# A change to a kernel

A Trainium2 kernel in raw Bass. Each change is traced through the code before it is run; then its result is given, and at the end why.

## The inputs

From the reference program:

~~~python
kernel_name = 'mk_adj_preln_d1_adj_512_03c6d8'
_drawn_inputs = setup_inputs
def setup_inputs(seed: int = 0):
    np.random.seed(seed)
    _w = jnp.asarray
    def _rec_inputs():
        import jax
        import jax.numpy as jnp
        _gk = jax.random.key(seed)
        x = 7.34e-05 + 1 * jax.random.normal(jax.random.fold_in(_gk, 1), (16, 1024, 512), jnp.float32)
        _w = (1.0 + jnp.arange(1024, dtype=jnp.float32)) ** -0.5
        _w = _w / _w.mean()
        _pij = jnp.clip(0.015625 * _w[:, None] * _w[None, :], 0.0, 1.0)
        _a = jax.random.uniform(jax.random.fold_in(_gk, 2), (1024, 1024)) < _pij
        _a = jnp.logical_or(_a, jnp.swapaxes(_a, -1, -2))
        _a = jnp.logical_or(_a, jnp.eye(1024, dtype=bool))
        _af = _a.astype(jnp.float32)
        adj = _af
        return x, adj
    x, adj = _rec_inputs()
    def _L0_gnn_setup():
        import jax, jax.numpy as jnp
        import numpy as np
        B, N, D, H = (16, 1025, 512, 8)
        LN_EPS = 1e-05
        def _make_mask(key, n):
            n_proto = n - 1
            adj = jax.random.bernoulli(key, 0.03, (n_proto, n_proto)).astype(jnp.float32)
            adj = jnp.clip(adj + adj.T + jnp.eye(n_proto, dtype=jnp.float32), 0.0, 1.0)
            mask = jnp.zeros((n, n), dtype=jnp.float32)
            mask = mask.at[0, :].set(1.0).at[:, 0].set(1.0)
            mask = mask.at[1:, 1:].set(adj)
            return mask
        key = jax.random.key(seed)
        ks = jax.random.split(key, 7)
        s = 1.0 / np.sqrt(D)
        return {'x': jax.random.normal(ks[0], (B, N, D), dtype=jnp.float32), 'w_qkv': jax.random.uniform(ks[1], (D, 3 * D), dtype=jnp.float32, minval=-s, maxval=s), 'w_proj': jax.random.uniform(ks[2], (D, D), dtype=jnp.float32, minval=-s, maxval=s), 'b_proj': jnp.zeros((D,), dtype=jnp.float32), 'ln_gamma': jnp.ones((D,), dtype=jnp.float32), 'ln_beta': jnp.zeros((D,), dtype=jnp.float32), 'attn_mask': _make_mask(ks[3], N)}
    _L0_gnn_all = _L0_gnn_setup()
    _L0_gnn_in = {k: v for k, v in _L0_gnn_all.items() if k in ('w_qkv', 'w_proj', 'b_proj', 'ln_gamma', 'ln_beta', )}
    del _L0_gnn_all
    return {
        "x": x,
        "adj": adj,
        "L0_gnn_w_qkv": _L0_gnn_in["w_qkv"],
        "L0_gnn_w_proj": _L0_gnn_in["w_proj"],
        "L0_gnn_b_proj": _L0_gnn_in["b_proj"],
        "L0_gnn_ln_gamma": _L0_gnn_in["ln_gamma"],
        "L0_gnn_ln_beta": _L0_gnn_in["ln_beta"],
    }
def setup_inputs(seed=0):
    import zlib
    import numpy as np
    out = dict(_drawn_inputs(seed))
    spreads = {'L0_gnn_b_proj': (0.0, 0.1), 'L0_gnn_ln_gamma': (1.0, 0.2), 'L0_gnn_ln_beta': (0.0, 0.1)}
    factors = {}
    for name, (base, spread) in spreads.items():
        noise = np.random.default_rng([zlib.crc32(name.encode()), seed]).standard_normal(out[name].shape)
        drawn = base * np.exp(spread * noise) if base else spread * noise
        out[name] = jnp.asarray(drawn.astype(out[name].dtype))
    for name, factor in factors.items():
        out[name] = (out[name] * factor).astype(out[name].dtype)
    return out
~~~

## The kernel

This version passes the check below. Parts that the changes do not touch are left out, as marked.

~~~python
# ... lines 1 to 3 stand in the diff
from concourse import mybir
P = 128
B, N, D = 16, 1024, 512
HEADS = 8
HD = D // HEADS
TILES = N // P
KT = D // P
PAIRS = HEADS // 2
CHUNKS = TILES // 2
SLOTS = PAIRS * TILES
# ... lines 14 to 17 left out
F16 = mybir.dt.float16
# ... lines 19 to 28 left out
H_SCALE_LOG2 = 8
W_TOP_LOG2 = 13
ATT_LOG2 = -8
OUT_OF_PSUM = 2.0 ** (ATT_LOG2 - H_SCALE_LOG2)
P_SCALE = 2.0 ** 14
# ... lines 34 to 40 stand in the diff
    (("qk", 3, 1), 0), (("qk", 3, 2), 0), (("qk", 3, 3), 0), (("v", 0, 0), 1),
    (("v", 0, 1), 1), (("qk", 0, 0), 1), (("qk", 0, 1), 1), (("v", 0, 2), 1),
    (("qk", 0, 2), 1), (("v", 0, 3), 1), (("proj", 0), 0), (("proj", 1), 0),
# ... lines 44 to 57 stand in the diff
    unit, of = SLOT[s]
# ... lines 59 to 71 stand in the diff
    with ExitStack() as ctx:
        def sb(name, shape, dt):
            return ctx.enter_context(nc.sbuf_tensor(name, shape, dt))
        def psum(name, shape, dt):
            return ctx.enter_context(nc.psum_tensor(name, shape, dt))
        def sem(name):
            return ctx.enter_context(nc.semaphore(name))
# ... lines 79 to 86 left out
        ident = sb("ident", [P, P], F32)
        ht = sb("ht", [P, 2, KT, N], F16)
        ht_hi, ht_lo = ht[:, 0], ht[:, 1]
        q_hi = sb("q_hi", [P, 2, N], F16)
        q_lo = sb("q_lo", [P, 2, N], F16)
        k_hi = sb("k_hi", [P, 2, N], F16)
        k_lo = sb("k_lo", [P, 2, N], F16)
# ... lines 94 to 108 stand in the diff
        inv_b = sb("inv_b", [P, 2, 2 * P], F32)
        o_f = sb("o_f", [P, 2, 2 * P], F32)
# ... lines 111 to 120 left out
        x_next = w_stage[:].rearrange("p k n -> p (k n)")[:, 0:TILES * D].rearrange("p (t n) -> p t n", t=TILES)
        h_rows = [h_first[:], *(x_next[:, t, :].bitcast(F16) for t in range(TILES - 1))]
        probs = (probs_even[:], w_stage[:].rearrange("p k n -> p (k n)")[:, TILES * D:].rearrange("p (h n) -> p h n", h=2))
# ... lines 124 to 130 left out
        clamped_bits = sb("clamped_bits", [P, 2], I32)
        w_scale = sb("w_scale", [P, 2], I32)
# ... lines 133 to 139 stand in the diff
        ps_o = psum("ps_o", [P, 2 * P], F32)
        ps_f = psum("ps_f", [P, HALF], F32)
        spare = [ps_f[:], *(ps_t[:, half].rearrange("p a n -> p (a n)") for half in range(2))]
        late = {2: ps_f[:], 3: ps_s[:, 0, 0:HALF], 4: ps_s[:, 0, HALF:N], 5: ps_s[:, 1, 0:HALF], 6: ps_s[:, 1, HALF:N],
# ... lines 144 to 149 left out
        adj_loaded = [sem(f"adj_loaded{half}") for half in range(2)]
        x_next_loaded = [sem(f"x_next_loaded{half}") for half in range(2)]
# ... lines 152 to 157 left out
        consts_ready = sem("consts_ready")
# ... lines 159 to 161 left out
        w_max_ready = sem("w_max_ready")
        scale_ready = sem("scale_ready")
        w_high = sem("w_high")
        w_ready = sem("w_ready")
# ... lines 166 to 172 stand in the diff
        inv_out = sem("inv_out")
        inv_back = [sem(f"inv_back{c}") for c in range(2)]
        transposed = sem("transposed")
        pt_high = sem("pt_high")
        pt_ready = sem("pt_ready")
        heads_ready = sem("heads_ready")
# ... lines 179 to 181 left out
        done = {k: sem(f"{k}_done") for k in ("ht", "qk", "v", "proj")}
# ... lines 183 to 193 left out
        h_turned = [sem(f"h_turned{t}") for t in range(TILES)]
# ... lines 195 to 200 left out
        x_plus_beta = sem("x_plus_beta")
        x_plus_o = sem("x_plus_o")
# ... lines 203 to 206 left out
        def count(unit, b):
            if unit[0] in ("proj", "ht"):
                return b * TILES + unit[1] + 1
            if unit[0] == "qk":
                return (b * PAIRS + unit[1]) * 4 + unit[2] + 1
            return (b * 2 + unit[1]) * 4 + unit[2] + 1
        def since(eng, signal, n):
            if isinstance(n, int) and n <= 0:
                return
            eng.wait_ge(signal, n)
# ... lines 217 to 226 left out
        def run(batch):
            for b in range(B):
# ... lines 229 to 238 stand in the diff
                    sp.wait_ge(out_stored[r], 16 * stores(b, t - RING))
                elif b == 0:
                    sp.wait_ge(done["ht"], t + 1)
                else:
                    sp.wait_ge(out_stored[r], 16 * stores(b - 1, t + RING))
                sp.dma_start(xt[:, r, :], x_tiles[b * TILES + t]).then_inc(x_loaded[r], 16)
            def store(b, t):
                r = t % RING
                sp.wait_ge(out_ready, b * TILES + t + 1)
                sp.dma_start(out_tiles[b * TILES + t], xt[:, r, :]).then_inc(out_stored[r], 16)
            def turn_rows(b, t):
                sp.wait_ge(done["v"], count(("v", 1, 3), b - 1))
                sp.wait_ge(done["qk"], count(("qk", PAIRS - 1, 1 if t < TILES // 2 else 3), b - 1))
                sp.wait_ge(h_split, (b - 1) * TILES + t + 1)
# ... lines 253 to 258 stand in the diff
                sp.dma_start(inv_rows[n % 2].rearrange("r (block q) -> block r q", q=BLOCK),
                             inv_turned[:, n % 2, :]).then_inc(inv_out, 16)
            def spread_sums(n):
                sp.wait_ge(inv_out, 16 * (n + 1))
                rows = inv_rows[n % 2].rearrange("(h s) q -> h (s q)", s=2)
                since(sp, o_scaled, n - 1)
                for h in range(2):
                    sp.dma_start(inv_b[h * HD:(h + 1) * HD, n % 2, :],
                                 rows[h:h + 1, :].broadcast_to([HD, 2 * P])).then_inc(inv_back[n % 2], 16)
            def batch(b, first, last):
# ... lines 269 to 294 stand in the diff
            for k in range(KT):
                sp.dma_start(w_stage[:, k, :], w_rows[k]).then_inc(w_loaded[k], 16)
            sp.dma_start(x_first, x[0].rearrange("(t p) d -> p t d", p=P)[:, RING:TILES, :]).then_inc(x_first_loaded, 16)
            adj_rows = adj.rearrange("(t p) n -> p t n", p=P)
            for half in range(2):
                if half == 1:
                    sp.dma_start(wo_stage, w_proj.rearrange("(k p) n -> p k n", p=P)).then_inc(w_out_loaded, 16)
                tiles = slice(half * TILES // 2, (half + 1) * TILES // 2)
                sp.dma_start(adj_stage[:, tiles, :], adj_rows[:, tiles, :]).then_inc(adj_loaded[half], 16)
            for row, tile, signal in ((b_proj, bias_b, bias_loaded), (gamma, gamma_b, gamma_loaded),
# ... lines 305 to 311 stand in the diff
                sp.dma_start(out_tiles[(B - 1) * TILES + t], x_next[:, t, :]).then_inc(out_stored[t % RING], 16)
            for r in range(RING):
                sp.wait_ge(out_stored[r], 16 * stores(B - 1, RING + r))
        @block.tensor
        def _(pe):
            def scores(b, s):
                w, j = s // TILES, s % TILES
                a, rows = w % 2, slice(j * P, (j + 1) * P)
                if j == 0:
                    pe.wait_ge(read["qk"], (b * PAIRS + w) * 4 + 3)
                if j == TILES // 2:
                    pe.wait_ge(read["qk"], (b * PAIRS + w) * 4 + 4)
                since(pe, exp_ready, 2 * (b * SLOTS + s))
                for n in range(2):
                    keys = slice(n * HALF, (n + 1) * HALF)
                    for i, (q, k) in enumerate(((q_lo, k_hi), (q_hi, k_lo), (q_hi, k_hi))):
                        for h in range(2):
                            part = slice(h * HD, (h + 1) * HD)
# ... lines 330 to 349 stand in the diff
                    for ve, pe_ in ((1, 0), (0, 1), (0, 0)):
# ... lines 351 to 357 stand in the diff
            def values_of(b, s, first):
                part = (s + 1) % 2
# ... lines 360 to 364 left out
            def split_matmuls(dst, stationary, moving, tiles):
                for k in tiles:
                    for sa, mo in ((0, 1), (1, 0), (0, 0)):
                        last = nc.tensor.matmul(dst, stationary(k, sa), moving(k, mo), start=(k == 0 and mo == 1),
# ... lines 369 to 371 left out
            def do(unit, part, parts, b, before, bank):
# ... lines 373 to 375 left out
                if kind in ("qk", "v") and part == 0:
                    first_tile, tiles = (4 * (unit[2] // 2), 4) if kind == "qk" else (2 * unit[2], 2)
# ... lines 378 to 389 left out
                elif kind == "qk":
# ... lines 391 to 393 left out
                    last = split_matmuls(bank, lambda k, e: w_[e][:, k, col:col + P],
                                         lambda k, e: h_[e][:, k, rows], tiles)
                else:
                    _, half, i = unit
                    col = 2 * D + half * 2 * P
                    for e2 in range(2 * part // parts, 2 * (part + 1) // parts):
                        rows = slice((2 * i + e2) * P, (2 * i + e2 + 1) * P)
                        last = split_matmuls(bank[:, e2 * 2 * P:(e2 + 1) * 2 * P],
# ... lines 402 to 405 left out
            def h_transposes(b, t, tile, bank):
                pe.wait_ge(h_ready, b * TILES + t + 1)
                for k in range(KT):
                    last = nc.tensor.transpose(bank[:, k * P:(k + 1) * P], tile[:, k * P:(k + 1) * P], ident[:])
                last.then_inc(done["ht"], 1)
            def batch(b, first, last):
                before = (("ht", 6), 0) if first else (SLOT[SLOTS - 1][0], b - 1)
                for s in range(SLOTS):
                    g = b * SLOTS + s
                    behind = s > 0 or not first
                    here = unit_at(s, first, last)
                    if first and s == SLOTS - 2:
# ... lines 418 to 428 stand in the diff
                    if here:
                        before = (here[0], b + here[1])
            def spread_top(matrix):
                pe.wait_ge(w_top_ready, matrix + 1)
                nc.tensor.transpose(ps_o[:, 0:P], w_spread[:], ident[:]).then_inc(w_spread_out, 1)
# ... lines 434 to 440 left out
            for k in range(KT):
                pe.wait_ge(w_ready, k + 1)
                for i in range(2):
                    do(("qk", 0, i), k, KT, 0, None, spare_qk[i])
# ... lines 445 to 453 stand in the diff
            for part in range(2):
                values(B - 1, PAIRS - 1, CHUNKS - 1, part)
            for t in range(4, TILES):
                do(("proj", t), 0, 1, B - 1, (("proj", 2), B - 1) if t == 7 else None, late[t])
        @block.vector
        def _(dve):
            def invert_sums(n):
                dve.wait_ge(exp_ready, 4 * n + 4)
                nc.vector.reciprocal(inv_sum[:, n % 2, 0:4].rearrange("p (h s) -> p s h", h=2),
                                     row_sum[:, 2 * n % RING:2 * n % RING + 2, :]).then_inc(inverted, 1)
            def turn_sums(n):
# ... lines 465 to 478 stand in the diff
                dve.wait_ge(scores_ready, g + 1)
                carry_wait()
                nc.vector.tensor_tensor_reduce(ps_s[:, h, :], ps_s[:, h, :], mask[:, j, :], score_scale[:],
                                               HUGE, ALU.add, ALU.min, neg_max[:, h:h + 1]).then_inc(masked, 1)
            def scale_heads(n):
# ... lines 484 to 490 stand in the diff
                dve.wait_ge(high["ht"], b * TILES + t + 1)
                rows = slice(t * P, (t + 1) * P)
                nc.vector.scalar_tensor_tensor(
                    out=ht_lo[:, :, rows], in0=bank.rearrange("p (k n) -> p k n", k=KT),
                    scalar=2.0 ** H_SCALE_LOG2, in1=ht_hi[:, :, rows], op0=ALU.mult,
                    op1=ALU.subtract).then_inc(read["ht"], 1)
            def take(unit, b, bank):
# ... lines 498 to 505 left out
                elif kind == "qk":
                    _, pair, i = unit
                    to, of = (q_lo, q_hi) if i % 2 else (k_lo, k_hi)
# ... lines 509 to 520 left out
            def o_statistics(t, n):
                dve.wait_ge(read["proj"], n)
                nc.vector.bn_stats(o_st[:, t % 2, :], o_t[:, t % 2, :]).then_inc(o_stats, 1)
                dve.wait_ge(o_stats, n)
                carry_wait()
                nc.vector.bn_aggr(o_mv[:, t % 2, :], o_st[:, t % 2, :]).then_inc(o_moments, 1)
            def standardise(b, t):
                n = b * TILES + t + 1
                dve.wait_ge(o_dev, n)
                since(dve, out_ready, n - 2)
                nc.vector.tensor_scalar(norm_t[:, t % 2, :], o_t[:, t % 2, :], o_mv[:, t % 2, 0:1], o_aff[:, t % 2, 1:2],
                                        ALU.subtract, ALU.mult).then_inc(o_normed, 1)
# ... lines 533 to 536 left out
            def finish_late(t):
                n = (B - 1) * TILES + t + 1
                dve.wait_ge(o_moments, n)
                since(dve, out_ready, n - 2)
                nc.vector.scalar_tensor_tensor(
                    out=norm_t[:, t % 2, :], in0=o_t[:, t % 2, :], scalar=o_mv[:, t % 2, 0:1], in1=gamma_b[:],
                    op0=ALU.subtract, op1=ALU.mult).then_inc(o_normed, 1)
                dve.wait_ge(o_normed, n)
                dve.wait_ge(o_dev, n)
                dve.wait_ge(x_plus_o, n + 2)
                nc.vector.scalar_tensor_tensor(
                    out=x_next[:, t, :], in0=norm_t[:, t % 2, :], scalar=o_aff[:, t % 2, 1:2],
                    in1=x_next[:, t, :], op0=ALU.mult, op1=ALU.add).then_inc(out_ready, 1)
            def x_statistics(b, t):
                n = b * TILES + t + 1
                first = isinstance(b, int) and b == 0
                if first and t < RING:
                    dve.wait_ge(x_loaded[t], 16)
# ... lines 555 to 561 stand in the diff
                carry_wait()
                nc.vector.bn_aggr(x_mv[:, t % 2, :], x_st[:, t % 2, :]).then_inc(x_moments, 1)
# ... lines 564 to 594 stand in the diff
                        scale(1)
                    if first and s == 7:
# ... lines 597 to 610 left out
            def scale(matrix):
# ... lines 612 to 652 left out
            prep(nc.vector.tensor_scalar(
                product_bits[:, 0:1], clamped_bits[:, 0:1], 2.0,
                -float((127 + 2 * (W_TOP_LOG2 + ATT_LOG2) + ATT_LOG2_SCALE) << MANT), ALU.mult, ALU.add))
            prep(nc.vector.tensor_scalar(score_scale[:], product_bits[:, 0:1].bitcast(F32), -1.0, None, ALU.mult))
            for i in range(3):
# ... lines 658 to 671 stand in the diff
            finish_late(3)
            scale_heads(g // 2)
# ... lines 674 to 677 left out
        def _(act):
            def high_ht(b, t, bank):
                act.wait_ge(done["ht"], b * TILES + t + 1)
                rows = slice(t * P, (t + 1) * P)
                nc.scalar.activation(ht_hi[:, :, rows], bank.rearrange("p (k n) -> p k n", k=KT),
                                     ACT.Copy, scale=2.0 ** H_SCALE_LOG2).then_inc(high["ht"], 1)
            def high_v(unit, b, bank):
                _, half, i = unit
                act.wait_ge(done["v"], count(unit, b))
                nc.scalar.activation(v[:, half, 0, 2 * i:2 * i + 2, :], bank.rearrange("p (e n) -> p e n", e=2),
                                     ACT.Copy, scale=OUT_OF_PSUM).then_inc(high["v"], 1)
            def high_qk(unit, b, bank):
                _, pair, i = unit
                to = q_hi if i % 2 else k_hi
# ... lines 692 to 707 stand in the diff
                nc.scalar.activation(ot_hi[:, w, c * 2 * P:(c + 1) * 2 * P], o_f[:, n % 2, :],
                                     ACT.Copy).then_inc(ot_high, 1)
# ... lines 710 to 718 stand in the diff
                act.wait_ge(h_ready, n + TILES)
                if t:
                    act.wait_ge(h_split, n - 1)
                elif b > 1:
                    act.wait_ge(h_turned[0], 16 * (b - 1))
                nc.scalar.activation(h_rows[t][:, 0:D], x_next[:, t, :], ACT.Copy).then_inc(h_high, 1)
            def relu_norm(b, t):
                act.wait_ge(x_affine, b * TILES + t + 1)
                tile = ln_tile(t, isinstance(b, int) and b == 0)
                nc.scalar.activation(tile, tile, ACT.Relu,
                                     bias=x_aff[:, t % 2, 3:4], scale=x_aff[:, t % 2, 1:2]).then_inc(h_ready, 1)
# ... lines 730 to 750 stand in the diff
                        relu_norm(b + 1, STATS_AT[s - 1])
                    if first and s == 6:
                        act.wait_ge(scale_ready, 2)
                        nc.scalar.activation(wo_hi[:], wo_stage, ACT.Copy,
                                             scale=w_scale[:, 1:2].bitcast(F32)).then_inc(w_high, 1)
# ... lines 756 to 764 left out
            for k in range(KT):
                nc.scalar.activation(w_hi[:, k, :], w_stage[:, k, :], ACT.Copy,
                                     scale=w_scale[:, 0:1].bitcast(F32)).then_inc(w_high, 1)
                if k + 1 < KT:
                    high_ht(0, KT + k + 1, spare[(KT + k + 1) % len(spare)])
                if KT + k + 2 < TILES:
# ... lines 771 to 780 stand in the diff
        def _(pool):
            def x_scale_and_shift(b, t):
                n, a = b * TILES + t + 1, t % 2
                pool.wait_ge(x_moments, n)
                since(pool, h_ready, n - 2)
                nc.gpsimd.tensor_tensor(x_aff[:, a, 0:1], x_mv[:, a, 1:2], eps[:], ALU.add).then_inc(x_var, 1)
                nc.gpsimd.tensor_tensor(x_aff[:, a, 2:3], x_mv[:, a, 0:1], minus_one[:], ALU.mult).then_inc(x_neg, 1)
                pool.wait_ge(x_var, n)
                nc.gpsimd.tensor_tensor(x_aff[:, a, 1:2], x_aff[:, a, 0:1], minus_half[:], ALU.pow).then_inc(x_dev, 1)
                pool.wait_ge(x_neg, n)
                pool.wait_ge(x_dev, n)
                if b:
                    nc.gpsimd.tensor_tensor(x_aff[:, a, 1:2], x_aff[:, a, 1:2], h_scale[:], ALU.mult).then_inc(x_grown, 1)
                    pool.wait_ge(x_grown, n - TILES)
                nc.gpsimd.tensor_tensor(x_aff[:, a, 3:4], x_aff[:, a, 2:3], x_aff[:, a, 1:2],
                                        ALU.mult).then_inc(x_affine, 1)
# ... lines 797 to 800 left out
            def reciprocal_deviation(b, t):
                n, a = b * TILES + t + 1, t % 2
                pool.wait_ge(o_moments, n)
                nc.gpsimd.tensor_tensor(o_aff[:, a, 0:1], o_mv[:, a, 1:2], eps[:], ALU.add).then_inc(o_var, 1)
                pool.wait_ge(o_var, n)
                nc.gpsimd.tensor_tensor(o_aff[:, a, 1:2], o_aff[:, a, 0:1], minus_half[:], ALU.pow).then_inc(o_dev, 1)
# ... lines 807 to 810 left out
            def low_heads(n):
# ... lines 812 to 814 left out
                nc.gpsimd.tensor_tensor(ot_lo[:, w, rows], o_f[:, n % 2, :], ot_hi[:, w, rows],
                                        ALU.subtract).then_inc(ot_ready, 1)
            def low_rows(b, t):
                n = (b - 1) * TILES + t + 1
# ... lines 819 to 827 stand in the diff
                reciprocal_deviation(B - 1, t)
            def finish(b, t):
                n, r = b * TILES + t + 1, t % RING
                pool.wait_ge(o_normed, n)
                nc.gpsimd.tensor_tensor(norm_t[:, t % 2, :], norm_t[:, t % 2, :], gamma_b[:], ALU.mult).then_inc(o_gamma, 1)
                pool.wait_ge(o_gamma, n)
                pool.wait_ge(x_plus_o, n + 2)
                nc.gpsimd.tensor_tensor(xt[:, r, :], xt[:, r, :], norm_t[:, t % 2, :], ALU.add).then_inc(out_ready, 1)
# ... lines 836 to 863 stand in the diff
            nc.gpsimd.memset(inv_sum[:], 0.0).then_inc(sums_cleared, 1)
# ... lines 865 to 871 stand in the diff
                pool.wait_ge(adj_loaded[j // (TILES // 2)], 16)
                nc.gpsimd.tensor_scalar(mask[:, j, :], adj_stage[:, j, :], 0.0, MASKED, ALU.is_equal,
                                        ALU.mult).then_inc(mask_ready, 1)
# ... lines 875 to 880 stand in the diff
            begin_late(3)
            low_heads(B * SLOTS // 2 - 1)
# ... lines 883 to 898 left out
~~~

## The check

Each version is built for the chip and then run in the instruction-level simulator with its race detector on. The run must end, and the outputs must be finite and agree with the reference within bounds. A version can fail by a data race, a semaphore race, a deadlock, NaN or inf, wrong values, a read of memory that it has not written, or a refusal by the build. The simulator fills memory that was never written with NaN and refuses most reads of bytes that still belong to an earlier tile.

## Change 1, to the kernel above

~~~diff
--- before.py
+++ after.py
@@ -1,3 +1,4 @@
+import math
 from contextlib import ExitStack
 import numpy as np
 import concourse.bass as bass
@@ -34,7 +35,7 @@
 MANT = 23
 SLOT = (
     (("proj", 2), -1), (("qk", 0, 3), 0), (("proj", 3), -1), (("qk", 1, 0), 0),
-    (("proj", 4), -1), (("qk", 1, 1), 0), (("proj", 5), -1), (("qk", 1, 2), 0),
+    (("proj", 4), -1), (("qk", 1, 1), 0), (("qk", 1, 2), 0), (("proj", 5), -1),
     (("proj", 6), -1), (("qk", 1, 3), 0), (("proj", 7), -1), (("qk", 2, 0), 0),
     (("qk", 2, 1), 0), (("qk", 2, 2), 0), (("qk", 2, 3), 0), (("v", 1, 0), 0),
     (("v", 1, 1), 0), (("v", 1, 2), 0), (("v", 1, 3), 0), (("qk", 3, 0), 0),
@@ -44,14 +45,15 @@
 )
 assert len(SLOT) == SLOTS
 FIRST = (
-    (("v", 0, 0), 0), (("v", 0, 1), 0), (("v", 0, 2), 0), (("qk", 0, 3), 0), (("v", 0, 3), 0),
+    (("v", 0, 0), 0), (("v", 0, 1), 0), (("qk", 0, 3), 0), (("v", 0, 2), 0), (("v", 0, 3), 0),
     (("qk", 1, 0), 0), (("qk", 1, 1), 0), (("qk", 1, 2), 0), None, (("qk", 1, 3), 0), None,
 )
-SPLIT_AT = {14 + t: t for t in range(TILES)}
+STATS_AT = {6: 0, 12: 1, 13: 2, 14: 3, 15: 4, 16: 5, 17: 6, 18: 7}
+SPLIT_AT = {10: 0, 17: 1, 18: 2, 19: 3, 20: 4, 21: 5, 22: 6, 23: 7}
 TURN_AT = {21: (0, 1), 22: (2, 3), 23: (4,), 24: (5,), 25: (6,), 26: (7,)}
-STATS_AT = {12 + t: t for t in range(TILES)}
-LOAD_AT = {22: (0, 0), 23: (1, 0), 24: (2, 0), 25: (3, 0), 2: (4, -1), 4: (5, -1), 5: (6, -1), 7: (7, -1)}
-STORE_AT = {1: 0, 2: 1, 3: 2, 5: 3, 7: 4, 9: 5, 11: 6, 13: 7}
+NEXT_AT = {1 + t: t for t in range(TILES)}
+LOAD_AT = {22: (0, 0), 24: (1, 0), 26: (2, 0), 28: (3, 0), 4: (4, -1), 5: (5, -1), 7: (6, -1), 9: (7, -1)}
+STORE_AT = {3: 0, 4: 1, 5: 2, 7: 3, 9: 4, 12: 5, 13: 6, 15: 7}
 def unit_at(s, first, last):
     if first and s < len(FIRST):
         return FIRST[s]
@@ -59,13 +61,16 @@
     if last and of > 0:
         return None
     return unit, of
-def unit_before(s, first, last):
-    if s:
-        return unit_at(s - 1, first, last)
+def unit_ago(s, slots, first, last):
+    if s >= slots:
+        return unit_at(s - slots, first, last)
     if first:
         return None
-    unit, of = SLOT[SLOTS - 1]
+    unit, of = SLOT[SLOTS + s - slots]
     return unit, of - 1
+def proj_ago(s, slots, first, last):
+    unit = unit_ago(s, slots, first, last)
+    return (unit[0][1], unit[1]) if unit and unit[0][0] == "proj" else None
 def build(nc, x, adj, w_qkv, w_proj, b_proj, gamma, beta, out):
     x_tiles = x.rearrange("b (t p) d -> (b t) p d", p=P)
     out_tiles = out.rearrange("b (t p) d -> (b t) p d", p=P)
@@ -94,15 +99,18 @@
         v = sb("v", [P, 2, 2, TILES, 2 * P], F16)
         probs_even = sb("probs_even", [P, 2, N], F32)
         pt = sb("pt", [P, 2, 2, 2, TILES, 2 * P], F16)
+        p_half = sb("p_half", [P, 2, 2, N], F16)
         ot_hi = sb("ot_hi", [P, PAIRS, N], F16)
         ot_lo = sb("ot_lo", [P, PAIRS, N], F16)
         xt = sb("xt", [P, RING, D], F32)
         o_t = sb("o_t", [P, 2, D], F32)
         h_first = sb("h_first", [P, 2 * D], F16)
         h_scale = sb("h_scale", [P, 1], F32)
-        extra = sb("extra", [P, 7168], F16)
         norm_t = sb("norm_t", [P, 2, D], F32)
         neg_max = sb("neg_max", [P, 2], F32)
+        grown_max = sb("grown_max", [P, 2], F32)
+        log_scale = sb("log_scale", [P, 1], F32)
+        heads_scale = sb("heads_scale", [P, 1], F32)
         row_sum = sb("row_sum", [P, RING, 2], F32)
         inv_sum = sb("inv_sum", [P, 2, BLOCK], F32)
         inv_turned = sb("inv_turned", [P, 2, BLOCK], F32)
@@ -133,7 +141,7 @@
         product_bits = sb("product_bits", [P, 2], I32)
         score_scale = sb("score_scale", [P, 1], F32)
         proj_scale = sb("proj_scale", [P, 1], I32)
-        adj_stage = pt[:].rearrange("p a e h t n -> p (a e h t n)").bitcast(F32).rearrange("p (t n) -> p t n", t=TILES)
+        adj_stage = pt[:].rearrange("p c h e t n -> p (c h e t n)").bitcast(F32).rearrange("p (t n) -> p t n", t=TILES)
         inv_rows = nc.dram_tensor("inv_rows", (2, BLOCK, P), F32).ap()
         ps_s = psum("ps_s", [P, 2, N], F32)
         ps_t = psum("ps_t", [P, 2, 4, P], F32)
@@ -166,7 +174,11 @@
         mask_ready = sem("mask_ready")
         scores_ready = sem("scores_ready")
         masked = sem("masked")
+        max_grown = sem("max_grown")
         exp_ready = sem("exp_ready")
+        p_high = sem("p_high")
+        p_split = sem("p_split")
+        p_turned = [[sem(f"p_turned{e}{a}") for a in range(2)] for e in range(2)]
         sums_cleared = sem("sums_cleared")
         inverted = sem("inverted")
         inv_in_rows = sem("inv_in_rows")
@@ -229,10 +241,9 @@
                 batch(b, b == 0, b == B - 1)
         @block.sync
         def _(sp):
-            def load_x_next(b, half):
-                tiles = slice(half * TILES // 2, (half + 1) * TILES // 2)
-                x_rows = x[b].rearrange("(t p) d -> p t d", p=P)
-                sp.dma_start(x_next[:, tiles, :], x_rows[:, tiles, :]).then_inc(x_next_loaded[half], 16)
+            def load_x_next(b, t):
+                x_rows = x[b].rearrange("(t p) d -> t p d", p=P)
+                sp.dma_start(x_next[:, t, :], x_rows[t]).then_inc(x_next_loaded[t // (TILES // 2)], 16)
             def load_res(b, t):
                 r = t % RING
                 if t >= RING:
@@ -253,6 +264,14 @@
                 rows = slice(t * P, (t + 1) * P)
                 sp.dma_start(ht[:].rearrange("p e k n -> p (e k) n")[:, :, rows], h_rows[t],
                              transpose=True).then_inc(h_turned[t], 16)
+            def turn_probs(g, e):
+                n, a = g // 2, g % 2
+                sp.wait_ge(p_split if e else p_high, g + 1)
+                if n < 2:
+                    sp.wait_ge(mask_ready, TILES // 2 * (n + 1))
+                since(sp, heads_ready, n - 1)
+                sp.dma_start(pt[:, n % 2, 0, e, :, a * P:(a + 1) * P], p_half[:, a, e, :],
+                             transpose=True).then_inc(p_turned[e][a], 16)
             def send_sums(n):
                 sp.wait_ge(inv_in_rows, n + 1)
                 since(sp, inv_back[n % 2], 32 * (n // 2))
@@ -269,26 +288,30 @@
                 if first:
                     sp.wait_ge(w_ready, KT)
                 for s in range(SLOTS):
+                    g = b * SLOTS + s
+                    n = g // 2 - 1
+                    if g:
+                        turn_probs(g - 1, 0)
+                    if n >= 0 and s % 2 == 0:
+                        send_sums(n)
+                    if n >= 0 and s % 2 == 1:
+                        spread_sums(n)
+                    if g:
+                        turn_probs(g - 1, 1)
+                    if s in TURN_AT and not last:
+                        for t in TURN_AT[s]:
+                            turn_rows(b + 1, t)
+                    if s == 1 and not first:
+                        for t in range(TILES):
+                            sp.wait_ge(h_turned[t], 16 * b)
+                    if s in NEXT_AT:
+                        load_x_next(b if last else b + 1, NEXT_AT[s])
                     if s in STORE_AT and not first:
                         store(b - 1, STORE_AT[s])
                     if s in LOAD_AT:
                         t, of = LOAD_AT[s]
                         if not (first and of < 0 or last and of == 0):
                             load_res(b + of, t)
-                    if s == 2:
-                        if not first:
-                            for t in range(TILES):
-                                sp.wait_ge(h_turned[t], 16 * b)
-                        for half in range(2):
-                            load_x_next(b if last else b + 1, half)
-                    n = (b * SLOTS + s) // 2 - 1
-                    if n >= 0 and s % 2 == 1:
-                        spread_sums(n)
-                    if s in TURN_AT and not last:
-                        for t in TURN_AT[s]:
-                            turn_rows(b + 1, t)
-                    if n >= 0 and s % 2 == 0:
-                        send_sums(n)
             for t in range(RING):
                 sp.dma_start(xt[:, t, :], x_tiles[t]).then_inc(x_loaded[t], 16)
             w_rows = w_qkv.rearrange("(k p) n -> k p n", p=P)
@@ -305,7 +328,9 @@
                                       (beta, beta_b, beta_loaded)):
                 sp.dma_start(tile[:], row.rearrange("(a n) -> a n", a=1).broadcast_to([P, D])).then_inc(signal, 16)
             run(batch)
+            turn_probs(B * SLOTS - 1, 0)
             send_sums(B * SLOTS // 2 - 1)
+            turn_probs(B * SLOTS - 1, 1)
             spread_sums(B * SLOTS // 2 - 1)
             for t in range(TILES):
                 sp.wait_ge(out_ready, (B - 1) * TILES + t + 1)
@@ -330,20 +355,24 @@
                             last = nc.tensor.matmul(ps_s[:, h, keys], q[part, a, rows], k[part, a, keys],
                                                     start=(i == 0), stop=(i == 2))
                 last.then_inc(scores_ready, 1)
-            def transposes(g, h):
-                m = 2 * g + h
-                pe.wait_ge(exp_ready, m + 1)
+            def transposes(g):
+                pe.wait_ge(exp_ready, 2 * g + 2)
                 for half in range(2):
-                    since(pe, pt_ready, 2 * m - 1 + half)
+                    since(pe, pt_ready, 2 * g - 1 + half)
                     for i in range(4):
                         t = half * 4 + i
-                        last = nc.tensor.transpose(ps_t[:, half, i, :], probs[g % 2][:, h, t * P:(t + 1) * P], ident[:])
+                        last = nc.tensor.transpose(ps_t[:, half, i, :], probs[g % 2][:, 1, t * P:(t + 1) * P], ident[:])
                     last.then_inc(transposed, 1)
             def values(b, w, c, part):
                 n = (b * PAIRS + w) * CHUNKS + c
                 if part == 0:
-                    pe.wait_ge(pt_ready, 8 * (n + 1))
+                    pe.wait_ge(pt_ready, 4 * (n + 1))
+                    for e in range(2):
+                        for a in range(2):
+                            pe.wait_ge(p_turned[e][a], 16 * (n + 1))
                     since(pe, o_scaled, n)
+                    if n == 0:
+                        pe.wait_ge(w_max_ready, 2)
                 if c == 0 and w % 2 == 0:
                     pe.wait_ge(read["v"], (b * 2 + w // 2) * 4 + 2 * part + 2)
                 for t in range(4 * part, 4 * part + 4):
@@ -351,7 +380,7 @@
                         for h in range(2):
                             col = (w % 2) * P + h * HD
                             last = nc.tensor.matmul(ps_o[h * HD:(h + 1) * HD, :], v[:, w // 2, ve, t, col:col + HD],
-                                                    pt[:, c % 2, pe_, h, t, :], start=(t == 0 and ve == 1),
+                                                    pt[:, c % 2, h, pe_, t, :], start=(t == 0 and ve == 1),
                                                     stop=(t == TILES - 1 and ve == pe_))
                 if part == 1:
                     last.then_inc(heads_ready, 1)
@@ -418,11 +447,9 @@
                         pe.wait_ge(w_ready, KT + 1)
                     scores(b, s)
                     if behind:
-                        transposes(g - 1, 0)
+                        transposes(g - 1)
                     if here:
                         do(here[0], 0, 1, b + here[1], before, ps_f[:])
-                    if behind:
-                        transposes(g - 1, 1)
                     if first and s == 2:
                         spread_top(1)
                     values_of(b, s, first)
@@ -445,9 +472,8 @@
             do(("qk", 0, 2), 0, 1, 0, None, spare_qk[2])
             run(batch)
             g = B * SLOTS - 1
-            transposes(g, 0)
+            transposes(g)
             do(("proj", 2), 0, 1, B - 1, (("proj", 1), B - 1), late[2])
-            transposes(g, 1)
             values(B - 1, PAIRS - 1, CHUNKS - 2, 1)
             pe.wait_ge(exp_ready, 2 * B * SLOTS)
             do(("proj", 3), 0, 1, B - 1, None, late[3])
@@ -465,14 +491,14 @@
                 dve.wait_ge(inverted, n + 1)
                 since(dve, inv_out, 16 * (n - 1))
                 nc.vector.transpose(inv_turned[:, n % 2, :], inv_sum[:, n % 2, :]).then_inc(inv_in_rows, 1)
-            def low_transposed(g, h, j, chunk):
-                c, col = j // 2 % 2, j % 2 * P
+            def low_transposed(g):
+                c, col = g // 2 % 2, g % 2 * P
                 for half in range(2):
                     tiles = slice(half * 4, half * 4 + 4)
-                    dve.wait_ge(pt_high, 2 * (2 * g + h) + half + 1)
+                    dve.wait_ge(pt_high, 2 * g + half + 1)
                     nc.vector.scalar_tensor_tensor(
-                        out=pt[:, c, 1, h, tiles, col:col + P], in0=ps_t[:, half, :, :], scalar=P_SCALE,
-                        in1=pt[:, c, 0, h, tiles, col:col + P], op0=ALU.mult, op1=ALU.subtract).then_inc(pt_ready, 1)
+                        out=pt[:, c, 1, 1, tiles, col:col + P], in0=ps_t[:, half, :, :], scalar=P_SCALE,
+                        in1=pt[:, c, 1, 0, tiles, col:col + P], op0=ALU.mult, op1=ALU.subtract).then_inc(pt_ready, 1)
             def mask_and_max(g, h, j, first_window):
                 if first_window and h == 0:
                     dve.wait_ge(mask_ready, j + 1)
@@ -484,7 +510,7 @@
                 dve.wait_ge(heads_ready, n + 1)
                 dve.wait_ge(inv_back[n % 2], 32 * (n // 2 + 1))
                 since(dve, ot_ready, n - 1)
-                nc.vector.scalar_tensor_tensor(out=o_f[:, n % 2, :], in0=ps_o[:], scalar=1.0 / P_SCALE,
+                nc.vector.scalar_tensor_tensor(out=o_f[:, n % 2, :], in0=ps_o[:], scalar=heads_scale[:],
                                                in1=inv_b[:, n % 2, :], op0=ALU.mult,
                                                op1=ALU.mult).then_inc(o_scaled, 1)
             def low_ht(b, t, bank):
@@ -555,7 +581,7 @@
                 elif first:
                     dve.wait_ge(x_first_loaded, 16)
                 else:
-                    dve.wait_ge(x_next_loaded[t // (TILES // 2)], 16 * b)
+                    dve.wait_ge(x_next_loaded[t // (TILES // 2)], 16 * (TILES // 2) * (b - 1) + 16 * (t % (TILES // 2) + 1))
                 since(dve, x_affine, n - 2)
                 nc.vector.bn_stats(x_st[:, t % 2, :], ln_tile(t, first)).then_inc(x_stats, 1)
                 dve.wait_ge(x_stats, n)
@@ -564,31 +590,25 @@
             def batch(b, first, last):
                 for s in range(SLOTS):
                     g = b * SLOTS + s
-                    here, prior = unit_at(s, first, last), unit_before(s, first, last)
-                    behind = s > 0 or not first
-                    j, chunk = (s - 1) % TILES, b * (SLOTS // 2) + (s - 1) // 2
+                    here = unit_at(s, first, last)
+                    prior, two_ago = proj_ago(s, 1, first, last), proj_ago(s, 2, first, last)
                     if s % 2 and g >= 5:
                         scale_heads((g - 5) // 2)
+                    if s % 2 == 0 and g >= 2:
+                        invert_sums(g // 2 - 1)
+                        turn_sums(g // 2 - 1)
                     mask_and_max(g, 0, s % TILES, first and s < TILES)
-                    if behind:
-                        low_transposed(g - 1, 0, j, chunk)
                     mask_and_max(g, 1, s % TILES, first and s < TILES)
+                    if g:
+                        low_transposed(g - 1)
+                    if two_ago:
+                        standardise(b + two_ago[1], two_ago[0])
+                    if prior:
+                        o_statistics(prior[0], (b + prior[1]) * TILES + prior[0] + 1)
+                    if s in STATS_AT and not last:
+                        x_statistics(b + 1, STATS_AT[s])
                     if here:
                         take(here[0], b + here[1], ps_f[:])
-                    if here and here[0][0] == "proj":
-                        o_statistics(here[0][1], count(here[0], b + here[1]))
-                    if last and prior and prior[0] == ("proj", 0):
-                        finish_late(0)
-                    elif prior and prior[0][0] == "proj":
-                        standardise(b + prior[1], prior[0][1])
-                    if s in STATS_AT and not last:
-                        x_statistics(b + 1, STATS_AT[s])
-                    if s % 2 == 0 and g >= 2:
-                        invert_sums(g // 2 - 1)
-                    if behind:
-                        low_transposed(g - 1, 1, j, chunk)
-                    if s % 2 == 0 and g >= 2:
-                        turn_sums(g // 2 - 1)
                     if first and s == 1:
                         spread_largest(1, wo_stage.rearrange("p k n -> p (k n)"))
                     if first and s == 2:
@@ -658,14 +678,16 @@
                 take(("qk", 0, i), 0, spare_qk[i])
             dve.wait_ge(bias_loaded, 16)
             dve.wait_ge(sums_cleared, 1)
+            dve.wait_ge(consts_ready, 7)
             run(batch)
             g = B * SLOTS - 1
             invert_sums(g // 2)
             turn_sums(g // 2)
-            low_transposed(g, 0, TILES - 1, g // 2)
+            low_transposed(g)
+            o_statistics(1, (B - 1) * TILES + 2)
+            finish_late(0)
             finish_late(1)
             take_late(2)
-            low_transposed(g, 1, TILES - 1, g // 2)
             scale_heads(g // 2 - 1)
             finish_late(2)
             take_late(3)
@@ -692,16 +714,24 @@
                 rows = slice(i // 2 * HALF, (i // 2 + 1) * HALF)
                 act.wait_ge(done["qk"], count(unit, b))
                 nc.scalar.activation(to[:, pair % 2, rows], bank, ACT.Copy, scale=OUT_OF_PSUM).then_inc(high["qk"], 1)
-            def copy_transposed(g, h, j, chunk):
-                if j % 2 == 0 and h == 0:
-                    since(act, heads_ready, chunk - 1)
-                    if isinstance(chunk, int) and chunk < 2:
-                        act.wait_ge(mask_ready, TILES // 2 * (chunk + 1))
-                c, col = j // 2 % 2, j % 2 * P
+            def copy_transposed(g):
+                n, col = g // 2, g % 2 * P
+                if g % 2 == 0:
+                    since(act, heads_ready, n - 1)
+                if n < 2:
+                    act.wait_ge(mask_ready, TILES // 2 * (n + 1))
                 for half in range(2):
-                    act.wait_ge(transposed, 2 * (2 * g + h) + half + 1)
-                    nc.scalar.activation(pt[:, c, 0, h, half * 4:half * 4 + 4, col:col + P], ps_t[:, half, :, :],
+                    act.wait_ge(transposed, 2 * g + half + 1)
+                    nc.scalar.activation(pt[:, n % 2, 1, 0, half * 4:half * 4 + 4, col:col + P], ps_t[:, half, :, :],
                                          ACT.Copy, scale=P_SCALE).then_inc(pt_high, 1)
+            def grow_max(g):
+                act.wait_ge(masked, 2 * g + 1)
+                nc.scalar.activation(grown_max[:, g % 2:g % 2 + 1], neg_max[:, 0:1], ACT.Identity,
+                                     bias=log_scale[:]).then_inc(max_grown, 1)
+            def high_probs(g):
+                act.wait_ge(exp_ready, 2 * g + 1)
+                since(act, p_turned[0][g % 2], 16 * (g // 2))
+                nc.scalar.activation(p_half[:, g % 2, 0, :], probs[g % 2][:, 0, :], ACT.Copy).then_inc(p_high, 1)
             def high_heads(n):
                 w, c = n // CHUNKS % PAIRS, n % CHUNKS
                 act.wait_ge(o_scaled, n + 1)
@@ -710,9 +740,13 @@
             def exponential(g, h):
                 m = 2 * g + h
                 act.wait_ge(masked, m + 1)
-                since(act, transposed, 2 * (m - 4) + 2)
+                if h == 0:
+                    act.wait_ge(max_grown, g + 1)
+                    since(act, p_split, g - 1)
+                else:
+                    since(act, transposed, 2 * (g - 1))
                 nc.scalar.activation(probs[g % 2][:, h, :], ps_s[:, h, :], ACT.Exp,
-                                     bias=neg_max[:, h:h + 1], scale=-1.0,
+                                     bias=neg_max[:, 1:2] if h else grown_max[:, g % 2:g % 2 + 1], scale=-1.0,
                                      accum_out=row_sum[:, g % RING, h:h + 1]).then_inc(exp_ready, 1)
             def high_rows(b, t):
                 n = (b - 1) * TILES + t + 1
@@ -730,21 +764,19 @@
             def batch(b, first, last):
                 for s in range(SLOTS):
                     g = b * SLOTS + s
-                    behind = s > 0 or not first
-                    j, chunk = (s - 1) % TILES, b * (SLOTS // 2) + (s - 1) // 2
                     if s % 2 and g >= 5:
                         high_heads((g - 5) // 2)
-                    if behind:
-                        copy_transposed(g - 1, 0, j, chunk)
-                    exponential(g, 0)
+                    if g:
+                        copy_transposed(g - 1)
+                    grow_max(g)
+                    for h in range(2):
+                        exponential(g, h)
                     here = unit_at(s, first, last)
                     if here and here[0][0] == "qk":
                         high_qk(here[0], b + here[1], ps_f[:])
                     if here and here[0][0] == "v":
                         high_v(here[0], b + here[1], ps_f[:])
-                    exponential(g, 1)
-                    if behind:
-                        copy_transposed(g - 1, 1, j, chunk)
+                    high_probs(g)
                     if s in SPLIT_AT and not last:
                         high_rows(b + 1, SPLIT_AT[s])
                     if s - 1 in STATS_AT and not last:
@@ -771,10 +803,10 @@
                     relu_norm(0, KT + k + 2)
             for i in range(3):
                 high_qk(("qk", 0, i), 0, spare_qk[i])
+            act.wait_ge(consts_ready, 7)
             run(batch)
             g = B * SLOTS - 1
-            for h in range(2):
-                copy_transposed(g, h, TILES - 1, g // 2)
+            copy_transposed(g)
             for n in (g // 2 - 1, g // 2):
                 high_heads(n)
         @block.gpsimd
@@ -819,9 +851,13 @@
                 pool.wait_ge(h_high, n)
                 nc.gpsimd.tensor_tensor(h_rows[t][:, D:2 * D], x_next[:, t, :], h_rows[t][:, 0:D],
                                         ALU.subtract).then_inc(h_split, 1)
+            def low_probs(g):
+                pool.wait_ge(p_high, g + 1)
+                since(pool, p_turned[1][g % 2], 16 * (g // 2))
+                nc.gpsimd.tensor_tensor(p_half[:, g % 2, 1, :], probs[g % 2][:, 0, :], p_half[:, g % 2, 0, :],
+                                        ALU.subtract).then_inc(p_split, 1)
             def begin(b, t):
                 add_beta(b, t)
-                reciprocal_deviation(b, t)
                 add_o(b * TILES + t + 1, xt[:, t % RING, :], t % 2)
             def begin_late(t):
                 add_o((B - 1) * TILES + t + 1, x_next[:, t, :], t % 2)
@@ -836,28 +872,33 @@
             def batch(b, first, last):
                 for s in range(SLOTS):
                     g = b * SLOTS + s
+                    prior, two_ago, four_ago = (proj_ago(s, slots, first, last) for slots in (1, 2, 4))
+                    if g:
+                        low_probs(g - 1)
                     if s % 2 and g >= 5:
                         low_heads((g - 5) // 2)
-                    prior = unit_before(s, first, last)
-                    two_ago = unit_before(s - 1, first, last) if s else None if first else (SLOT[SLOTS - 2][0], -1)
-                    if last and prior and prior[0] == ("proj", 0):
+                    if two_ago:
+                        reciprocal_deviation(b + two_ago[1], two_ago[0])
+                    if s - 1 in STATS_AT and not last:
+                        x_scale_and_shift(b + 1, STATS_AT[s - 1])
+                    if s - 1 in SPLIT_AT and not last:
+                        low_rows(b + 1, SPLIT_AT[s - 1])
+                    if last and prior == (0, 0):
                         begin_late(0)
-                    elif prior and prior[0][0] == "proj":
-                        begin(b + prior[1], prior[0][1])
-                    if two_ago and two_ago[0][0] == "proj":
-                        finish(b + two_ago[1], two_ago[0][1])
-                    if s in STATS_AT and not last:
-                        x_scale_and_shift(b + 1, STATS_AT[s])
-                    if s in SPLIT_AT and not last:
-                        low_rows(b + 1, SPLIT_AT[s])
+                    elif prior:
+                        begin(b + prior[1], prior[0])
+                    if four_ago:
+                        finish(b + four_ago[1], four_ago[0])
                     if s in STATS_AT and last:
                         t = STATS_AT[s]
-                        pool.wait_ge(x_next_loaded[t // (TILES // 2)], 16 * B)
+                        pool.wait_ge(x_next_loaded[t // (TILES // 2)],
+                                     16 * (TILES // 2) * (B - 1) + 16 * (t % (TILES // 2) + 1))
                         nc.gpsimd.tensor_tensor(x_next[:, t, :], x_next[:, t, :], beta_b[:],
                                                 ALU.add).then_inc(x_plus_beta, 1)
             nc.gpsimd.memset(ident[:], 0.0).then_inc(zeroed, 1)
             for tile, value in ((minus_half, -0.5), (minus_one, -1.0), (eps, EPS),
-                                (h_scale, 2.0 ** H_SCALE_LOG2)):
+                                (h_scale, 2.0 ** H_SCALE_LOG2), (log_scale, math.log(P_SCALE)),
+                                (heads_scale, 1.0 / P_SCALE)):
                 nc.gpsimd.memset(tile[:], value).then_inc(consts_ready, 1)
             for a in range(2):
                 nc.gpsimd.memset(o_t[:, a, :], 0.0).then_inc(x_plus_o, 1)
@@ -865,7 +906,8 @@
             pool.wait_ge(zeroed, 1)
             nc.gpsimd.affine_select(out=ident[:], in_=ident[:], compare_op=ALU.not_equal, fill=1.0, base=0,
                                     pattern=[[-1, P]], channel_multiplier=1).then_inc(ident_ready, 1)
-            pool.wait_ge(consts_ready, 4)
+            pool.wait_ge(consts_ready, 6)
+            nc.gpsimd.memset(heads_scale[0:HD], 1.0).then_inc(consts_ready, 1)
             for t in range(TILES):
                 x_scale_and_shift(0, t)
             for j in range(TILES):
@@ -875,6 +917,7 @@
             pool.wait_ge(beta_loaded, 16)
             pool.wait_ge(gamma_loaded, 16)
             run(batch)
+            low_probs(B * SLOTS - 1)
             begin_late(1)
             begin_late(2)
             low_heads(B * SLOTS // 2 - 2)
~~~

### Trace

1. Hunks in order.
 - `math` import. `SLOT` swaps proj 5 with qk(1,2); `FIRST` moves qk(0,3) earlier. New `STATS_AT`, `SPLIT_AT`, `NEXT_AT`, `LOAD_AT`, `STORE_AT`; `unit_ago` and `proj_ago` replace `unit_before`.
 - SBUF: `p_half` 8192 bytes per partition, three small tiles; `extra` (14336 bytes) goes. `pt` axes now mean c, h, e, t, n.
 - Semaphores `max_grown`, `p_high`, `p_split`, `p_turned[e][a]`.
 - SP: `load_x_next` is per tile, four DMAs per `x_next_loaded[half]`; `turn_probs` transposes `p_half` into `pt[:, c, 0]`; the order is rearranged.
 - PE: `transposes(g)` handles head 1 only; `values` waits on `p_turned`.
 - DVE: head 1 only in `low_transposed`; `heads_scale`; new wait counts in `x_statistics`; projection work moved later.
 - ACT: `grow_max`, `high_probs`, new waits in `exponential`.
 - Pool: `low_probs`, moved projection stages, two more constants, `heads_scale[0:HD]` rewritten.

2. Scale of head 0. Exp takes bias `grown_max` = neg_max + ln 2^14, so probabilities and `row_sum` both carry 2^14. `inv_b` cancels it, and `heads_scale` is 1.0 on partitions 0..63 and 2^-14 on 64..127, where head 1 has 2^14 from `P_SCALE` only. The largest value is 16384, inside fp16. The arithmetic agrees.

3. Are the constants written before use? Six memsets give `consts_ready` 6; Pool waits for 6 and then rewrites `heads_scale[0:HD]`, giving 7. ACT and DVE both wait for 7 before `run`. This orders the overwrite and the first reads.

4. `neg_max[:, 0:1]` has a new reader, `grow_max(g)`. Can slot g+1 overwrite it first? `exponential(g, 0)` waits `max_grown` g+1; PE's scores of g+1 wait `exp_ready` 2(g+1); the mask of g+1 waits `scores_ready`. The chain closes it.

5. `probs` reuse. `exponential(g, 0)` waits `p_split` g-1, the count after `low_probs(g-2)`, which itself waited for `high_probs(g-2)`. `exponential(g, 1)` waits `transposed` 2(g-1), the count after both halves of `transposes(g-2)`. For g = 2 these are 1 and 2. Both readers have finished.

6. `p_half` reuse and `p_turned`. Could turns n and n+1 share one count in flight? For g = 2(n+1)+a, `high_probs(g)` waits `p_turned[0][a]` ≥ 16(n+1) before giving `p_high`, on which the next e=0 turn waits. `low_probs` does the same for e=1. So turn n has fully landed before turn n+1 is issued. Rewriting the high half while `low_probs(g-2)` reads it is stopped by the `p_split` wait in step 5.

7. `pt` reuse. Turns and `copy_transposed` wait `heads_ready` n-1, when `values` n-2 is done. For n < 2 both wait `mask_ready` 4 or 8: `adj_stage` tiles 0..3 cover c=0 and tiles 4..7 cover c=1, 16384 bytes each. `values` waits `pt_ready` 4(n+1), two per slot over two slots. The counts match. Both transposing families, `turn_rows` and `turn_probs`, issue from SP, so the one-transpose-stream rule holds on the printed lines.

8. `ps_t`. PE waits `pt_ready` 2g-1+half, exactly the read of that half at g-1; DVE waits `pt_high` after ACT. Each half is one bank, so no two engines meet there.

9. Projection pipeline. proj 5 is taken at slot 7, standardised at 9, finished at 11 and stored at 12; proj 6 at 8, 10, 12, 13; proj 7 at 10, 12, 14, 15. proj 7 retakes `o_t[1]` at slot 10, after standardise 5 at 9. proj 0 at slot 30 finishes at slot 2, just as DVE's standardise 2 waits `out_ready` for it; Pool's work there needs only DVE slot 1 or earlier. No cycle is seen. `add_beta` and `add_o` are left out. In the last batch, `o_statistics(1)` and `finish_late(0)` follow the run, and `begin_late(0)` at slot 31 supplies their x and deviation.

10. `x_next` write after read. `for t in range(TILES): sp.wait_ge(h_turned[t], 16 * b)` at s == 1 precedes the first `NEXT_AT` load at that slot. `h_rows` occupying `x_next` is therefore read out first.

11. `x_next` loads and their reads. `load_x_next(b + 1, NEXT_AT[s])` issues tiles 0, 1, 2, 3 at slots 1, 2, 3, 4, each with `.then_inc(x_next_loaded[0], 16)`. Tiles 4..7 at slots 5..8 use `x_next_loaded[1]`. The DVE wait is `16 * (TILES // 2) * (b - 1) + 16 * (t % (TILES // 2) + 1)`. For batch 1: tile 0 waits 16, tile 1 waits 32, tile 2 waits 48, tile 3 waits 64. Does 16 mean that tile 0 has landed?

12. Is tile 1's load issued only after tile 0's completed? SP between slots 1 and 2 waits on `p_high`, `p_split`, `inv_in_rows` and the like. None is `x_next_loaded` and none follows from tile 0's arrival: the first consumer is `x_statistics(b + 1, 0)` at DVE slot 6, and SP has no need of it before slot 4's issue. So more than one DMA can be in flight on one semaphore.

13. The Trainium skill states that a DMA's 16 increments come from engines finishing independently, that completion is not FIFO per issuing engine, and that two DMAs in flight sharing a semaphore let a wait for 16 pass before the first has landed. If nothing else orders the waiter after tile 0's load, eight increments of tile 0 and eight of tile 1 meet the wait of 16 while half of tile 0 is missing. `bn_stats` would then read unfinished bytes.

14. Could slot distance close it? STATS_AT puts tile 0 at slot 6 and tile 1 at slot 12, long after issue, but elapsed time is no ordering edge. The waits for the last tile of each half, 64(b) in total, are unambiguous: tiles 3 and 7. The former code waited `16 * b` on a single DMA per half per batch, so it had no partial counts. Elsewhere in flight DMAs have their own semaphores (`w_loaded[k]`, `h_turned[t]`, `x_loaded[r]`) or are awaited as a total (`inv_back`, 32). Pool in the last batch repeats the partial wait with B in place of b.

15. Weighing. The head-0 transpose path, its scaling and its buffer reuse close. Partial waits on `x_next_loaded` remain, first met by `x_statistics(1, 0)` in batch 0. The doubt is whether the detector treats loads of one queue as finishing in order. The forecast is a semaphore race at that wait, with the unordered read of `x_next` as its consequence.

Verdict before the run: it fails with a semaphore race (chance of passing: 24 in 100).

### Result

The version failed with a data race.

~~~text
RaceCondition: Single-core race (core 0)
READ(xt) without proper synchronization with prior op WRITE(xt) which is Pool instruction #2209, but this READ is only synchronized with Pool instructions through #2205.
Prior Instruction I-68525 :  PL TensorTensor wait:S[x_loaded1]>=496 out=[dt.float32@xt_set+512:[[2048, 128], [1, 512]]] in=[dt.float32@xt_set+512:[[2048, 128], [1, 512]], dt.float32@beta_b_set:[[512, 128], [1, 512]]] op=AluOpType.add  update:S[x_plus_beta]++1
Current Instruction I-68528 :  PL TensorTensor wait:S[x_plus_beta]>=118 out=[dt.float32@xt_set+512:[[2048, 128], [1, 512]]] in=[dt.float32@xt_set+512:[[2048, 128], [1, 512]], dt.float32@o_t_set+512:[[1024, 128], [1, 512]]] op=AluOpType.add  update:S[x_plus_o]++1
~~~

## Trying a fix

The read of xt+512 by `add_o` waits for `x_plus_beta` >= 118, synchronised only through Pool instruction #2205. The write is #2209, tile 5's beta add. 118 is 14 * 8 + 5 + 1, so this is tile 5 of batch 14, begun in slot 8 of the last batch. `STATS_AT` now holds `6: 0`, so that batch adds beta to `x_next[:, 0, :]` in slot 6, on the same semaphore. That add supplies count 118 before tile 5's add; tiles 6 and 7 suffer alike. Formerly the first came in slot 12, after tile 7 began in slot 11. The late adds must follow tile 7's: slots 11 to 18 give that order, move tile 0 alone and spare the statistics schedule. The partial `x_next_loaded` waits of steps 11 to 13 also become totals per half, in both places.

~~~diff
--- before.py
+++ after.py
@@ -582,5 +582,5 @@
                     dve.wait_ge(x_first_loaded, 16)
                 else:
-                    dve.wait_ge(x_next_loaded[t // (TILES // 2)], 16 * (TILES // 2) * (b - 1) + 16 * (t % (TILES // 2) + 1))
+                    dve.wait_ge(x_next_loaded[t // (TILES // 2)], 16 * (TILES // 2) * b)
                 since(dve, x_affine, n - 2)
                 nc.vector.bn_stats(x_st[:, t % 2, :], ln_tile(t, first)).then_inc(x_stats, 1)
@@ -890,8 +890,7 @@
                     if four_ago:
                         finish(b + four_ago[1], four_ago[0])
-                    if s in STATS_AT and last:
-                        t = STATS_AT[s]
-                        pool.wait_ge(x_next_loaded[t // (TILES // 2)],
-                                     16 * (TILES // 2) * (B - 1) + 16 * (t % (TILES // 2) + 1))
+                    if last and 11 <= s < 11 + TILES:
+                        t = s - 11
+                        pool.wait_ge(x_next_loaded[t // (TILES // 2)], 16 * (TILES // 2) * B)
                         nc.gpsimd.tensor_tensor(x_next[:, t, :], x_next[:, t, :], beta_b[:],
                                                 ALU.add).then_inc(x_plus_beta, 1)
~~~

Counts 118 to 120 now come from tiles 5 to 7, and 121 to 128 from the late adds, in order. Waiting for 64 per half and batch counts all four loads; half 0 is issued by SP slot 4 and half 1 by slot 8, before their readers in slots 6 and 15, so no cycle appears. The next loads follow every `h_turned`. The remaining risk is a second fault in the tail after the last batch, whose helpers are partly left out. Chance of passing: 77 in 100.

The patched version passed the check.

The run confirms that the two hunks together pass; neither was tested alone, and the patched version was not run on a chip. The patch cures the reported fault: tile t's late add again gives 121 + t. Of the late adds it moves only tile 0's, from slot 6 to slot 11. The full waits remove the partial counts of `x_next_loaded`, but no run shows that the check needed this, and the statistics and late adds of every tile now wait for all four loads of its half.

## Why change 1 failed

A numbered wait on a counter with two producers covers an increment only while that increment comes no later than the number. The message points to the rule that decides the case: on one engine too, a read needs a wait that covers the write, or an explicit drain between them. Before the change, the increments of `x_plus_beta` came in the order of the numbers, so the wait of each `add_o` covered its own tile's beta add. In the last batch, tile 0's late add, moved to slot 6, supplied count 118 before tile 5's add did.

On a chip the effect is unclear: both operands start at the same partition, and the Trainium skill's GPSIMD page names staleness between different Q7 cores, not within one.

The trace in hindsight. Step 14 looked at the guilty block and checked only its load wait: "Pool in the last batch repeats the partial wait with B in place of b." Its `.then_inc(x_plus_beta, 1)` was never counted. Step 9 listed the projection slots and stopped at "`add_beta` and `add_o` are left out", without counting their increments. The printed code shows the second producer, the number n passed to `add_o`, and the old and new `STATS_AT`, so the moved increment was visible. The bodies of `add_beta` and `add_o` are left out; the message shows that the beta add raises `x_plus_beta` and that the read of `add_o` waits for it, and the count of the fix rests on that.

The semaphore race forecast in step 15 was not the one reported. The patched version replaces the shared partial waits of steps 11 to 13 with totals, so its pass does not settle whether the check accepts them. The skill's DMA page calls that pattern unsafe on trn2.

To carry over. When a schedule table moves, list every block that the table gates and re-count each semaphore with several producers: an increment moved ahead of one that a numbered wait must cover can let that wait pass early.
